# Raw Bass megakernel for layernorm, Mamba-2 mixer and routed-LoRA FFN, with hand-placed semaphores on five engine streams

A Trainium2 kernel in raw Bass, reviewed for correctness before it was run.

## The reference

~~~python
import numpy as np
import jax
import jax.numpy as jnp
def _softmax(x, axis=-1):
    return jax.nn.softmax(x, axis=axis)
def _gelu(x):
    return jax.nn.gelu(x, approximate=True)
def _silu(x):
    return jax.nn.silu(x)
def _sigmoid(x):
    return jax.nn.sigmoid(x)
def _layernorm(x, axis=-1, eps=1e-05):
    m = jnp.mean(x, axis=axis, keepdims=True)
    v = jnp.var(x, axis=axis, keepdims=True)
    return (x - m) / jnp.sqrt(v + eps)
def _scatter_add(tgt, idx, src, axis=0):
    return tgt.at[idx].add(src)
def _segment_sum(src, seg, n):
    return jax.ops.segment_sum(src, seg, n)
kernel_name = 'mk_prb_d1_jaxref_r8_eed30f'
def setup_inputs(seed: int=0):
    np.random.seed(seed)
    _w = jnp.asarray
    def _L0_attn_setup():
        import jax, jax.numpy as jnp
        import numpy as np
        HID = 512
        H = 128
        P = 64
        N = 128
        G = 8
        K = 4
        CH = 128
        INTER = H * P
        CONV_DIM = INTER + 2 * G * N
        PROJ = INTER + CONV_DIM + H
        EPS = 1e-05
        def segsum(x):
            T = x.shape[-1]
            xe = jnp.repeat(x[..., None], T, axis=-1)
            strict = jnp.tril(jnp.ones((T, T), bool), -1)
            s = jnp.cumsum(jnp.where(strict, xe, 0.0), axis=-2)
            keep = jnp.tril(jnp.ones((T, T), bool), 0)
            return jnp.where(keep, s, -jnp.inf)
        def _mamba2(hidden_states, in_proj_w, conv_w, conv_b, dt_bias, A_log, D, norm_weight, out_proj_w):
            b, L, _ = hidden_states.shape
            nchunk = L // CH
            proj = hidden_states @ in_proj_w.T
            gate, hBC, dt = jnp.split(proj, [INTER, INTER + CONV_DIM], axis=-1)
            xp = jnp.pad(hBC.transpose(0, 2, 1), ((0, 0), (0, 0), (K - 1, 0)))
            xc = jax.lax.conv_general_dilated(xp, conv_w, (1,), 'VALID', feature_group_count=CONV_DIM, dimension_numbers=('NCW', 'OIW', 'NCW'))
            hBC = jax.nn.silu((xc + conv_b[None, :, None]).transpose(0, 2, 1))
            hs, Bx, Cx = jnp.split(hBC, [INTER, INTER + G * N], axis=-1)
            A = -jnp.exp(A_log)
            dt = jax.nn.softplus(dt + dt_bias)
            hs = hs.reshape(b, L, H, P)
            rep = H // G
            Bm = jnp.tile(Bx.reshape(b, L, G, N), (1, 1, rep, 1))
            Cm = jnp.tile(Cx.reshape(b, L, G, N), (1, 1, rep, 1))
            D_res = D[None, None, :, None] * hs
            X = (hs * dt[..., None]).reshape(b, nchunk, CH, H, P)
            A_dt = (A[None, None, :] * dt).reshape(b, nchunk, CH, H).transpose(0, 3, 1, 2)
            Bc = Bm.reshape(b, nchunk, CH, H, N)
            Cc = Cm.reshape(b, nchunk, CH, H, N)
            A_cs = jnp.cumsum(A_dt, axis=-1)
            Lmat = jnp.exp(segsum(A_dt))
            Gm = jnp.einsum('bclhn,bcshn->bclsh', Cc, Bc)
            M = Gm * Lmat.transpose(0, 2, 3, 4, 1)
            Y_diag = jnp.einsum('bclsh,bcshp->bclhp', M, X)
            decay_states = jnp.exp(A_cs[..., -1:] - A_cs)
            B_decay = Bc * decay_states.transpose(0, 2, 3, 1)[..., None]
            states = jnp.einsum('bclhn,bclhp->bchpn', B_decay, X)
            states = jnp.concatenate([jnp.zeros_like(states[:, :1]), states], axis=1)
            A_last = jnp.pad(A_cs[..., -1], ((0, 0), (0, 0), (1, 0)))
            decay_chunk = jnp.exp(segsum(A_last)).transpose(0, 3, 2, 1)
            new_states = jnp.einsum('bzjh,bzhpn->bjhpn', decay_chunk, states)
            prev_states = new_states[:, :-1]
            sdo = jnp.exp(A_cs).transpose(0, 2, 3, 1)
            Y_off = jnp.einsum('bclhn,bchpn->bclhp', Cc, prev_states) * sdo[..., None]
            y = (Y_diag + Y_off).reshape(b, L, H, P) + D_res
            scan_out = y.reshape(b, L, INTER)
            xg = scan_out * jax.nn.silu(gate)
            xr = xg.reshape(b, L, G, INTER // G)
            xr = xr * jax.lax.rsqrt(jnp.mean(xr * xr, axis=-1, keepdims=True) + EPS)
            normed = xr.reshape(b, L, INTER) * norm_weight
            return normed @ out_proj_w.T
        key = jax.random.key(seed)
        ks = jax.random.split(key, 6)
        b, L = (2, 256)
        hidden_states = jax.random.normal(ks[0], (b, L, HID), jnp.float32)
        in_proj_w = jax.random.normal(ks[1], (PROJ, HID), jnp.float32) * HID ** (-0.5)
        conv_w = jax.random.normal(ks[2], (CONV_DIM, 1, K), jnp.float32) * 0.2
        conv_b = jax.random.normal(ks[3], (CONV_DIM,), jnp.float32) * 0.02
        dt_bias = jnp.ones((H,), jnp.float32)
        A_log = jnp.log(jnp.arange(1, H + 1, dtype=jnp.float32))
        D = jnp.ones((H,), jnp.float32)
        norm_weight = jnp.ones((INTER,), jnp.float32)
        out_proj_w = jax.random.normal(ks[4], (HID, INTER), jnp.float32) * INTER ** (-0.5)
        return dict(hidden_states=hidden_states, in_proj_w=in_proj_w, conv_w=conv_w, conv_b=conv_b, dt_bias=dt_bias, A_log=A_log, D=D, norm_weight=norm_weight, out_proj_w=out_proj_w)
    _L0_attn_in = _L0_attn_setup()
    def _L0_ffn_setup():
        import jax, jax.numpy as jnp
        import numpy as np
        RANKS = (8, 16, 32, 64)
        TOPK = 1
        SCALING = 1.0 / 4
        key = jax.random.key(seed)
        ks = jax.random.split(key, 7)
        D_IN, D_OUT, MAX_R, N_RANKS = (512, 512, 64, len(RANKS))
        B_, S_ = (4, 256)
        return {'hidden_states': jax.random.normal(ks[0], (B_, S_, D_IN), jnp.float32), 'W': jax.random.normal(ks[1], (D_OUT, D_IN), jnp.float32) * 0.02, 'b': jax.random.normal(ks[2], (D_OUT,), jnp.float32) * 0.02, 'A': jax.random.normal(ks[3], (MAX_R, D_IN), jnp.float32) * 0.02, 'B': jnp.zeros((D_OUT, MAX_R), jnp.float32) + jax.random.normal(ks[4], (D_OUT, MAX_R), jnp.float32) * 0.02, 'gate_w': jax.random.normal(ks[5], (N_RANKS, D_IN), jnp.float32) * 0.02, 'gate_b': jax.random.normal(ks[6], (N_RANKS,), jnp.float32) * 0.02}
    _L0_ffn_in = _L0_ffn_setup()
    _d = {'L0_attn_hidden_states': _L0_attn_in['hidden_states'], 'L0_attn_in_proj_w': _L0_attn_in['in_proj_w'], 'L0_attn_conv_w': _L0_attn_in['conv_w'], 'L0_attn_conv_b': _L0_attn_in['conv_b'], 'L0_attn_dt_bias': _L0_attn_in['dt_bias'], 'L0_attn_A_log': _L0_attn_in['A_log'], 'L0_attn_D': _L0_attn_in['D'], 'L0_attn_norm_weight': _L0_attn_in['norm_weight'], 'L0_attn_out_proj_w': _L0_attn_in['out_proj_w'], 'L0_ffn_W': _L0_ffn_in['W'], 'L0_ffn_b': _L0_ffn_in['b'], 'L0_ffn_A': _L0_ffn_in['A'], 'L0_ffn_B': _L0_ffn_in['B'], 'L0_ffn_gate_w': _L0_ffn_in['gate_w'], 'L0_ffn_gate_b': _L0_ffn_in['gate_b']}
    _x0 = _d['L0_attn_hidden_states']
    _d['L0_attn_hidden_states'] = jax.random.normal(jax.random.fold_in(jax.random.key(seed), 1), (2, 512, 512), dtype=_x0.dtype)
    del _x0
    return _d
def reference(L0_attn_hidden_states, L0_attn_in_proj_w, L0_attn_conv_w, L0_attn_conv_b, L0_attn_dt_bias, L0_attn_A_log, L0_attn_D, L0_attn_norm_weight, L0_attn_out_proj_w, L0_ffn_W, L0_ffn_b, L0_ffn_A, L0_ffn_B, L0_ffn_gate_w, L0_ffn_gate_b):
    def _L0_attn_ref(hidden_states, in_proj_w, conv_w, conv_b, dt_bias, A_log, D, norm_weight, out_proj_w):
        import jax, jax.numpy as jnp
        import numpy as np
        HID = 512
        H = 128
        P = 64
        N = 128
        G = 8
        K = 4
        CH = 128
        INTER = H * P
        CONV_DIM = INTER + 2 * G * N
        PROJ = INTER + CONV_DIM + H
        EPS = 1e-05
        def segsum(x):
            T = x.shape[-1]
            xe = jnp.repeat(x[..., None], T, axis=-1)
            strict = jnp.tril(jnp.ones((T, T), bool), -1)
            s = jnp.cumsum(jnp.where(strict, xe, 0.0), axis=-2)
            keep = jnp.tril(jnp.ones((T, T), bool), 0)
            return jnp.where(keep, s, -jnp.inf)
        def _mamba2(hidden_states, in_proj_w, conv_w, conv_b, dt_bias, A_log, D, norm_weight, out_proj_w):
            b, L, _ = hidden_states.shape
            nchunk = L // CH
            proj = hidden_states @ in_proj_w.T
            gate, hBC, dt = jnp.split(proj, [INTER, INTER + CONV_DIM], axis=-1)
            xp = jnp.pad(hBC.transpose(0, 2, 1), ((0, 0), (0, 0), (K - 1, 0)))
            xc = jax.lax.conv_general_dilated(xp, conv_w, (1,), 'VALID', feature_group_count=CONV_DIM, dimension_numbers=('NCW', 'OIW', 'NCW'))
            hBC = jax.nn.silu((xc + conv_b[None, :, None]).transpose(0, 2, 1))
            hs, Bx, Cx = jnp.split(hBC, [INTER, INTER + G * N], axis=-1)
            A = -jnp.exp(A_log)
            dt = jax.nn.softplus(dt + dt_bias)
            hs = hs.reshape(b, L, H, P)
            rep = H // G
            Bm = jnp.tile(Bx.reshape(b, L, G, N), (1, 1, rep, 1))
            Cm = jnp.tile(Cx.reshape(b, L, G, N), (1, 1, rep, 1))
            D_res = D[None, None, :, None] * hs
            X = (hs * dt[..., None]).reshape(b, nchunk, CH, H, P)
            A_dt = (A[None, None, :] * dt).reshape(b, nchunk, CH, H).transpose(0, 3, 1, 2)
            Bc = Bm.reshape(b, nchunk, CH, H, N)
            Cc = Cm.reshape(b, nchunk, CH, H, N)
            A_cs = jnp.cumsum(A_dt, axis=-1)
            Lmat = jnp.exp(segsum(A_dt))
            Gm = jnp.einsum('bclhn,bcshn->bclsh', Cc, Bc)
            M = Gm * Lmat.transpose(0, 2, 3, 4, 1)
            Y_diag = jnp.einsum('bclsh,bcshp->bclhp', M, X)
            decay_states = jnp.exp(A_cs[..., -1:] - A_cs)
            B_decay = Bc * decay_states.transpose(0, 2, 3, 1)[..., None]
            states = jnp.einsum('bclhn,bclhp->bchpn', B_decay, X)
            states = jnp.concatenate([jnp.zeros_like(states[:, :1]), states], axis=1)
            A_last = jnp.pad(A_cs[..., -1], ((0, 0), (0, 0), (1, 0)))
            decay_chunk = jnp.exp(segsum(A_last)).transpose(0, 3, 2, 1)
            new_states = jnp.einsum('bzjh,bzhpn->bjhpn', decay_chunk, states)
            prev_states = new_states[:, :-1]
            sdo = jnp.exp(A_cs).transpose(0, 2, 3, 1)
            Y_off = jnp.einsum('bclhn,bchpn->bclhp', Cc, prev_states) * sdo[..., None]
            y = (Y_diag + Y_off).reshape(b, L, H, P) + D_res
            scan_out = y.reshape(b, L, INTER)
            xg = scan_out * jax.nn.silu(gate)
            xr = xg.reshape(b, L, G, INTER // G)
            xr = xr * jax.lax.rsqrt(jnp.mean(xr * xr, axis=-1, keepdims=True) + EPS)
            normed = xr.reshape(b, L, INTER) * norm_weight
            return normed @ out_proj_w.T
        return _mamba2(hidden_states, in_proj_w, conv_w, conv_b, dt_bias, A_log, D, norm_weight, out_proj_w)
    def _L0_ffn_ref(hidden_states, W, b, A, B, gate_w, gate_b):
        import jax, jax.numpy as jnp
        import numpy as np
        RANKS = (8, 16, 32, 64)
        TOPK = 1
        SCALING = 1.0 / 4
        bsz, seq, d_in = hidden_states.shape
        out = jnp.einsum('bsd,od->bso', hidden_states, W) + b
        x = hidden_states.reshape(-1, d_in)
        scores = x @ gate_w.T + gate_b
        probs = jax.nn.softmax(scores, axis=-1)
        routing_weights, selected = jax.lax.top_k(probs, TOPK)
        routing_weights = routing_weights / jnp.sum(routing_weights, axis=-1, keepdims=True)
        lora_outputs = jnp.stack([x @ A[:r, :].T @ B[:, :r].T for r in RANKS], axis=1)
        sel = jnp.take_along_axis(lora_outputs, selected[:, :, None], axis=1)
        final = jnp.sum(sel * routing_weights[:, :, None], axis=1)
        return out + final.reshape(bsz, seq, -1)
    x = L0_attn_hidden_states
    xn = _layernorm(x, axis=-1)
    x = x + _L0_attn_ref(xn, L0_attn_in_proj_w, L0_attn_conv_w, L0_attn_conv_b, L0_attn_dt_bias, L0_attn_A_log, L0_attn_D, L0_attn_norm_weight, L0_attn_out_proj_w) + _L0_ffn_ref(xn, L0_ffn_W, L0_ffn_b, L0_ffn_A, L0_ffn_B, L0_ffn_gate_w, L0_ffn_gate_b)
    return x
_drawn_inputs = setup_inputs
def setup_inputs(seed=0):
    import zlib
    import numpy as np
    out = dict(_drawn_inputs(seed))
    spreads = {'L0_attn_dt_bias': (1.0, 0.2), 'L0_attn_D': (1.0, 0.2), 'L0_attn_norm_weight': (1.0, 0.2)}
    factors = {'L0_attn_A_log': 3.372, 'L0_ffn_b': 4.398, 'L0_ffn_gate_w': 2.808, 'L0_ffn_gate_b': 8.0}
    for name, (base, spread) in spreads.items():
        noise = np.random.default_rng([zlib.crc32(name.encode()), seed]).standard_normal(out[name].shape)
        drawn = base * np.exp(spread * noise) if base else spread * noise
        out[name] = jnp.asarray(drawn.astype(out[name].dtype))
    for name, factor in factors.items():
        out[name] = (out[name] * factor).astype(out[name].dtype)
    return out
~~~

## The kernel

A first version; none has passed the check yet.

The kernel computes x + mixer(layernorm(x)) + ffn(layernorm(x)) for two batches of 512 tokens in one launch. A per-batch prologue does layernorm, the transposed activations, the FFN with its masked LoRA, softplus for dt and the decay cumsum. Eight group slots then build causal C·B tables, and 64 two-head steps run as a software pipeline of depth three. Projections use float32r high/low splits in three products to keep near-fp32 accuracy, the scan treats the whole sequence as one chunk, and the semaphores passed to `start` are biased by `CR` so that their waits for a step before the first are already met.

~~~python
from contextlib import ExitStack
import numpy as np
import concourse.bass as bass
from concourse import mybir
F32 = mybir.dt.float32
F32R = mybir.dt.float32r
ALU = mybir.AluOpType
ACT = mybir.ActivationFunctionType
AXX = mybir.AxisListType.X
P = 128
NB, L, HID = 2, 512, 512
HEADS, HD, STATE, GROUPS, TAPS = 128, 64, 128, 8, 4
INTER = HEADS * HD
GN = GROUPS * STATE
KT = HID // P
NJ = L // P
STEPS = INTER // P
PER_GROUP = STEPS // GROUPS
EPS = 1e-5
RANKS = (8, 16, 32, 64)
MAXR = RANKS[-1]
NR = len(RANKS)
AG = MAXR + NR
TRI = [L - P * j for j in range(NJ)]
OFF = [sum(TRI[:j]) for j in range(NJ)]
TRIW = sum(TRI)
UNITS = 2 * GROUPS + STEPS
LOADS = GROUPS + STEPS
NPAR = 7
SERIES = [1.0 / (2 * k + 1) for k in range(8)]
PRO_ACT, PRO_POOL, PRO_PE = 6, 5, 6
PRO_DVE_VAR = 2 * NJ + 1
PRO_DVE_XN = PRO_DVE_VAR + NJ
PRO_DVE_XT = PRO_DVE_XN + NJ
PRO_DVE_SC = PRO_DVE_XT + 5
PRO_DVE_ABS = PRO_DVE_SC + 2
PRO_DVE_UM = PRO_DVE_ABS + 17
PRO_DVE_CS = PRO_DVE_UM + 16
PRO_DVE_UT = PRO_DVE_CS + 1
PRO_DVE = PRO_DVE_UT + NJ + 2 * NJ
CONST = 10
CR = 4
def mixer_kernel(nc, x, w_step, w_bc, w_dt, w_out, par, headpar, w_ffn, w_ag, w_b, b_ffn, b_gate, out):
    with ExitStack() as ctx:
        def sb(name, shape, dt=F32):
            return ctx.enter_context(nc.sbuf_tensor(name, shape, dt))
        def sem(name):
            return ctx.enter_context(nc.semaphore(name))
        cs_dram = nc.dram_tensor("cs_rows", [NB, HEADS, L], F32, kind="Internal").ap()
        ident = sb("ident", [P, P])
        causal = sb("causal", [P, P])
        ones = sb("ones", [P, L])
        par_sb = sb("par_sb", [P, UNITS, NPAR])
        hp = sb("hp", [P, 2])
        nA = sb("nA", [P, 2])
        w_b_sb = sb("w_b_sb", [MAXR, HID])
        b_row = sb("b_row", [P, HID])
        bg_row = sb("bg_row", [P, NR])
        minus_half = sb("minus_half", [P, NJ])
        xTh = sb("xTh", [P, KT, L], F32R)
        xTl = sb("xTl", [P, KT, L], F32R)
        gt = sb("gt", [P, GROUPS, TRIW])
        tab = sb("tab", [P, STEPS, 2, NJ, 2])
        acc = sb("acc", [P, NJ, HID])
        raw = sb("raw", [P, 2, 2 * KT * P])
        wh = sb("wh", [P, 2, 2 * KT * P], F32R)
        wl = sb("wl", [P, 2, 2 * KT * P], F32R)
        raw_o = sb("raw_o", [P, 2, HID])
        wn = sb("wn", [P, HID])
        woh = sb("woh", [P, 2, HID], F32R)
        wol = sb("wol", [P, 2, HID], F32R)
        cs_row = sb("cs_row", [P, 2, 2, L])
        mt = sb("mt", [P, 2, 2, TRIW])
        st = sb("st", [P, 2, 2, NJ, 2])
        stp = sb("stp", [P, 2, NPAR])
        hb = sb("hb", [P, 2, L + TAPS - 1])
        cv = sb("cv", [P, 2, L])
        th = sb("th", [P, 2, L])
        h2 = sb("h2", [P, 2, L])
        xt = sb("xt", [P, 2, NJ, P])
        tg = sb("tg", [P, L])
        sg = sb("sg", [P, 2, L])
        y1 = sb("y1", [P, L])
        xg = sb("xg", [P, 2, L])
        xh = sb("xh", [P, 2, L], F32R)
        xl = sb("xl", [P, 2, L], F32R)
        sq = sb("sq", [P, 2, L])
        sqa = sb("sqa", [P, L])
        ms = sb("ms", [P, NJ])
        rr = sb("rr", [P, NJ])
        rr2 = sb("rr2", [P, NJ])
        gflat = gt[:, :, :].rearrange("p g c -> p (g c)")
        xin = gflat[:, 0:NJ * HID].rearrange("p (j d) -> p j d", j=NJ)
        xn = gflat[:, NJ * HID:2 * NJ * HID].rearrange("p (j d) -> p j d", j=NJ)
        raw_f = mt[:, :, :, :].rearrange("p a b c -> p (a b c)")[:, 0:KT * HID]
        whf = wh[:, :, :].rearrange("p a c -> p (a c)")
        wlf = wl[:, :, :].rearrange("p a c -> p (a c)")
        stats = sb("stats", [P, NJ, 6])
        mv = sb("mv", [P, NJ, 2])
        ve = sb("ve", [P, NJ])
        rstd = sb("rstd", [P, NJ])
        ag = sb("ag", [P, NJ, AG])
        sc = sb("sc", [P, NJ, NR])
        smax = sb("smax", [P, NJ])
        eq = sb("eq", [P, NJ, NR])
        ex = sb("ex", [P, NJ, NR])
        se = sb("se", [P, NJ])
        rse = sb("rse", [P, NJ])
        pr = sb("pr", [P, NJ, NR])
        psel = sb("psel", [P, NJ])
        rpsel = sb("rpsel", [P, NJ])
        msk = sb("msk", [P, NR, NJ])
        seen = sb("seen", [P, NR, NJ])
        um = sb("um", [P, NJ, MAXR])
        uT = sb("uT", [MAXR, L])
        dv, dm, dab, de = cv[:, 0], cv[:, 1], th[:, 0], th[:, 1]
        dz, dw, dh, dden = sg[:, 0], sg[:, 1], y1[:, :], xg[:, 0]
        dtT, csT = xg[:, 1], sq[:, 0]
        def bank(name):
            return ctx.enter_context(nc.psum_tensor(name, [P, L], F32))
        bo = [bank(f"bo{j}") for j in range(NJ)]
        bh, bg, bt, by = bank("bh"), bank("bg"), bank("bt"), bank("by")
        ld_const = sem("ld_const")
        const_ok = sem("const_ok")
        waited = sem("waited")
        ld_x, ld_pw = sem("ld_x"), sem("ld_pw")
        ld_raw = [sem(f"ld_raw{i}") for i in range(2)]
        ld_rawo = [sem(f"ld_rawo{i}") for i in range(2)]
        ld_cs = [sem(f"ld_cs{i}") for i in range(2)]
        st_cs, st_out = sem("st_cs"), sem("st_out")
        pv, pa, pp, pe_ = sem("pro_dve"), sem("pro_act"), sem("pro_pool"), sem("pro_pe")
        a_hev, a_th, a_tg, a_ex, a_xh, a_sq, a_wh, a_g = (sem(n) for n in (
            "a_hev", "a_th", "a_tg", "a_ex", "a_xh", "a_sq", "a_wh", "a_g"))
        p_tap, p_wl, p_stp, p_st, p_wn, p_woh, p_wol, p_xl, p_sqa, p_zero, p_rr = (sem(n) for n in (
            "p_tap", "p_wl", "p_stp", "p_st", "p_wn", "p_woh", "p_wol", "p_xl", "p_sqa", "p_zero", "p_rr"))
        v_tap, v_h2, v_y1, v_xg, v_sg, v_d, v_m, v_x, v_g, v_ms, v_rr, v_acc = (sem(n) for n in (
            "v_tap", "v_h2", "v_y1", "v_xg", "v_sg", "v_d", "v_m", "v_x", "v_g", "v_ms", "v_rr", "v_acc"))
        t_b, t_c, t_gm, t_hs, t_g, t_t, t_y, t_out, t_ss = (sem(n) for n in (
            "t_b", "t_c", "t_gm", "t_hs", "t_g", "t_t", "t_y", "t_out", "t_ss"))
        def did(n, per=1, k=None):
            return n * per + (CR + (per if k is None else k))
        def landed(n, u):
            return n * 8 + (16 - 8 * u)
        def apart(eng):
            eng.sem_inc(waited, 1)
        def start(eng, sems):
            for s in sems:
                eng.sem_inc(s, CR)
        def slots(eng, b, slot, group_end):
            last = b * GROUPS + (GROUPS - 1)
            for m in (-2, -1, 0, 1):
                slot(b, m, m % 2, m, (m - 2) % PER_GROUP, b * GROUPS, False)
            with eng.Fori(0, GROUPS - 1) as r:
                for u in range(2):
                    slot(b, r * PER_GROUP + (2 + u), u, 2, u, b * GROUPS + r, u == 0)
                with eng.Fori(1, PER_GROUP // 2) as q:
                    for u in range(2):
                        slot(b, r * PER_GROUP + q * 2 + (2 + u), u, 2, q * 2 + u, b * GROUPS + r, False)
                group_end(b, b * GROUPS + r, 1)
            for m in range(STEPS + 2 - PER_GROUP, STEPS + 2):
                slot(b, m, m % 2, m, (m - 2) % PER_GROUP, last, m == STEPS + 2 - PER_GROUP)
            group_end(b, last, 0)
        def no_end(b, g, more):
            pass
        def has(m, k):
            return 0 <= m + k < STEPS
        def groups(eng, b, slot):
            slot(b, -1, 1, -1)
            slot(b, 0, 0, 0)
            with eng.Fori(0, GROUPS // 2 - 1) as q:
                for u in range(2):
                    slot(b, q * 2 + (1 + u), (1 + u) % 2, 1)
            slot(b, GROUPS - 1, (GROUPS - 1) % 2, GROUPS - 1)
            slot(b, GROUPS, 0, GROUPS)
        def bc(ap, j=NJ, n=HD):
            return ap.unsqueeze(3).broadcast_to([P, j, 2, n])
        block = ctx.enter_context(nc.Block())
        @block.sync
        def _(sp):
            sp.dma_start(par_sb[:, :, :], par).then_inc(ld_const, 16)
            sp.dma_start(hp[:, :], headpar).then_inc(ld_const, 16)
            sp.dma_start(w_b_sb[:, :], w_b).then_inc(ld_const, 16)
            sp.dma_start(b_row[:, :], b_ffn.unsqueeze(0).broadcast_to([P, HID])).then_inc(ld_const, 16)
            sp.dma_start(bg_row[:, :], b_gate.unsqueeze(0).broadcast_to([P, NR])).then_inc(ld_const, 16)
            def load_pair(b, n, par_, src):
                sp.wait_ge(p_wl, did(b * LOADS + (n - 2)))
                sp.dma_start(raw[:, par_, :], src).then_inc(ld_raw[par_], 16)
            def group_slot(b, g, u, at):
                if at + 1 < GROUPS:
                    load_pair(b, g + 1, (u + 1) % 2, w_bc[bass.ds(g + 1, 1)].rearrange("a p c -> p (a c)"))
            def slot(b, m, u, at, kk, grp, first):
                if has(at, 2):
                    load_pair(b, m + (2 + GROUPS), u, w_step[bass.ds(m + 2, 1)].rearrange("a p c -> p (a c)"))
                if has(at, 0):
                    sp.wait_ge(p_wol, did(b * STEPS + (m - 2)))
                    sp.dma_start(raw_o[:, u, :],
                                 w_out[bass.ds(m, 1)].rearrange("a p c -> p (a c)")).then_inc(ld_rawo[u], 16)
                if has(at, 1):
                    sp.wait_ge(v_d, did(b * STEPS + (m - 1), 2))
                    sp.dma_start(
                        cs_row[:, (u + 1) % 2, :, :].rearrange("p h l -> p (h l)"),
                        cs_dram[bass.ds(b, 1), bass.ds(m * 2 + 2, 2), :].rearrange("a h l -> a (h l)")
                        .broadcast_to([P, 2 * L])).then_inc(ld_cs[(u + 1) % 2], 16)
            with sp.Fori(0, NB) as b:
                sp.wait_ge(v_m, did(b * STEPS - 1, 2))
                sp.dma_start(xin, x[bass.ds(b, 1)].rearrange("a (j p) d -> p (a j) d", p=P)).then_inc(ld_x, 16)
                sp.wait_ge(t_y, did(b * STEPS - 1))
                sp.dma_start(raw_f, w_ffn).then_inc(ld_pw, 16)
                sp.wait_ge(p_wol, did(b * STEPS - 1))
                sp.dma_start(raw_o[:, 0, :], w_dt).then_inc(ld_pw, 16)
                sp.dma_start(raw_o[:, 1, 0:KT * AG], w_ag).then_inc(ld_pw, 16)
                groups(sp, b, group_slot)
                sp.wait_ge(pv, b * PRO_DVE + PRO_DVE_CS)
                sp.dma_start(cs_dram[bass.ds(b, 1)].rearrange("a h l -> h (a l)"), csT).then_inc(st_cs, 16)
                sp.wait_ge(st_cs, b * 16 + 16)
                apart(sp)
                slots(sp, b, slot, no_end)
                sp.wait_ge(v_acc, did(b * GROUPS + (GROUPS - 1)))
                sp.dma_start(out[bass.ds(b, 1)].rearrange("a (j p) d -> p (a j) d", p=P), acc[:, :, :])\
                    .then_inc(st_out, 16)
            sp.wait_ge(st_out, NB * 16 + 16)
        @block.scalar
        def _(act):
            start(act, (a_hev, a_th, a_tg, a_ex, a_xh, a_sq, a_wh, a_g))
            act.wait_ge(ld_const, 80)
            act.activation(nA[:, 0:1], hp[:, 1:2], ACT.Exp).then_inc(const_ok, 1)
            def split_hi(b, n, u):
                act.wait_ge(ld_raw[u], landed(b * LOADS + n, u))
                act.activation(wh[:, u, :], raw[:, u, :], ACT.Copy).then_inc(a_wh, 1)
            def evacuate(b, un, u, src):
                act.wait_ge(v_tap, did(b * UNITS + (un - 2), 3))
                act.activation(hb[:, u, TAPS - 1:], src[:, :], ACT.Copy).then_inc(a_hev, 1)
            def tanh_conv(b, un, u):
                act.wait_ge(v_tap, did(b * UNITS + un, 3))
                act.wait_ge(v_h2, did(b * UNITS + (un - 2)))
                act.activation(th[:, u, :], cv[:, u, :], ACT.Tanh, scale=0.5).then_inc(a_th, 1)
            def group_slot(b, g, u, at):
                if 0 <= at < GROUPS:
                    act.wait_ge(t_b, did(b * GROUPS + g))
                    evacuate(b, g * 2, 0, bh)
                    act.wait_ge(t_c, did(b * GROUPS + g))
                    evacuate(b, g * 2 + 1, 1, bg)
                if 1 <= at:
                    act.wait_ge(t_gm, did(b * GROUPS + (g - 1)))
                    for j in range(NJ - 1):
                        e = act.activation(gt[:, bass.ds(g - 1, 1), OFF[j] + P:OFF[j] + TRI[j]]
                                           .rearrange("p a c -> p (a c)"),
                                           bo[j][:, P:TRI[j]], ACT.Copy, scale=0.25)
                    e.then_inc(a_g, 1)
                if 0 <= at < GROUPS:
                    tanh_conv(b, g * 2, 0)
                    tanh_conv(b, g * 2 + 1, 1)
                if at + 1 < GROUPS:
                    if at >= 1:
                        act.wait_ge(t_c, did(b * GROUPS + (g - 1)))
                    else:
                        act.wait_ge(pe_, b * PRO_PE + PRO_PE)
                    split_hi(b, g + 1, (u + 1) % 2)
            def decays(b, m, u, h):
                act.wait_ge(v_d, did(b * STEPS + m, 2, h + 1))
                act.activation(mt[:, u, h, :], mt[:, u, h, :], ACT.Exp).then_inc(a_ex, 1)
            def slot(b, m, u, at, kk, grp, first):
                if has(at, 0):
                    decays(b, m, u, 0)
                    act.wait_ge(t_hs, did(b * STEPS + m))
                    evacuate(b, m + 2 * GROUPS, u, bh)
                    decays(b, m, u, 1)
                    tanh_conv(b, m + 2 * GROUPS, u)
                if has(at, -1):
                    act.wait_ge(v_xg, did(b * STEPS + (m - 1)))
                    act.wait_ge(t_out, did(b * STEPS + (m - 3)))
                    act.activation(xh[:, 1 - u, :], xg[:, 1 - u, :], ACT.Copy).then_inc(a_xh, 1)
                if has(at, 0):
                    act.wait_ge(t_g, did(b * STEPS + m))
                    act.wait_ge(v_sg, did(b * STEPS + (m - 1)))
                    act.activation(tg[:, :], bg[:, :], ACT.Tanh, scale=0.5).then_inc(a_tg, 1)
                if has(at, -1):
                    act.wait_ge(p_sqa, did(b * STEPS + (m - 3)))
                    act.activation(sq[:, 1 - u, :], xg[:, 1 - u, :], ACT.Square).then_inc(a_sq, 1)
                if has(at, 2):
                    if at >= 0:
                        act.wait_ge(t_g, did(b * STEPS + m))
                    else:
                        act.wait_ge(t_c, did(b * GROUPS + (GROUPS + m)))
                    split_hi(b, m + (2 + GROUPS), u)
            with act.Fori(0, NB) as b:
                act.wait_ge(pe_, b * PRO_PE + 1)
                for j in range(NJ):
                    e = act.activation(xTh[:, :, P * j:P * (j + 1)],
                                       bo[j][:, :].rearrange("p (k t) -> p k t", k=KT), ACT.Copy)
                e.then_inc(pa, 1)
                act.wait_ge(ld_pw, b * 48 + 48)
                act.wait_ge(t_g, did(b * STEPS - 1))
                act.wait_ge(t_out, did(b * STEPS - 1))
                act.activation(whf, raw_f, ACT.Copy).then_inc(pa, 1)
                act.activation(woh[:, 0, :], raw_o[:, 0, :], ACT.Copy).then_inc(pa, 1)
                act.activation(woh[:, 1, 0:KT * AG], raw_o[:, 1, 0:KT * AG], ACT.Copy).then_inc(pa, 1)
                act.wait_ge(pv, b * PRO_DVE + PRO_DVE_ABS)
                act.activation(de, dab, ACT.Exp, scale=-1.0).then_inc(pa, 1)
                act.wait_ge(pv, b * PRO_DVE + PRO_DVE_SC)
                act.activation(ex[:, :, :], sc[:, :, :], ACT.Exp).then_inc(pa, 1)
                groups(act, b, group_slot)
                slots(act, b, slot, no_end)
        @block.gpsimd
        def _(pool):
            start(pool, (p_tap, p_wl, p_stp, p_st, p_wn, p_woh, p_wol, p_xl, p_sqa, p_zero, p_rr))
            pool.sem_inc(st_out, 16)
            pool.memset(ident[:, :], 0.0).then_inc(const_ok, 1)
            pool.memset(causal[:, :], 1.0).then_inc(const_ok, 1)
            pool.memset(ones[:, :], 1.0).then_inc(const_ok, 1)
            pool.memset(minus_half[:, :], -0.5).then_inc(const_ok, 1)
            pool.memset(hb[:, :, 0:TAPS - 1], 0.0).then_inc(const_ok, 1)
            pool.memset(sqa[:, :], 0.0).then_inc(p_zero, 1)
            pool.wait_ge(const_ok, 6)
            pool.affine_select(out=ident[:, :], in_=ident[:, :], compare_op=ALU.not_equal, fill=1.0, base=0,
                               pattern=[[-1, P]], channel_multiplier=1).then_inc(const_ok, 1)
            pool.affine_select(out=causal[:, :], in_=causal[:, :], compare_op=ALU.is_ge, fill=0.0, base=0,
                               pattern=[[1, P]], channel_multiplier=-1).then_inc(const_ok, 1)
            pool.tensor_scalar(nA[:, 1:2], nA[:, 0:1], -1.0, 1.0, ALU.mult, ALU.mult).then_inc(const_ok, 1)
            def split_lo(b, n, u):
                pool.wait_ge(a_wh, did(b * LOADS + n))
                pool.tensor_tensor(wl[:, u, :], raw[:, u, :], wh[:, u, :].bitcast(F32), ALU.subtract)\
                    .then_inc(p_wl, 1)
            def unit_params(b, un, u, dst_free=None):
                pool.wait_ge(v_tap, did(b * UNITS + (un - 2), 3))
                apart(pool)
                pool.tensor_copy(stp[:, u, :], par_sb[:, bass.ds(un, 1), :].rearrange("p a c -> p (a c)"))\
                    .then_inc(p_stp, 1)
            def first_tap(b, un, u):
                pool.wait_ge(a_hev, did(b * UNITS + un))
                pool.wait_ge(v_h2, did(b * UNITS + (un - 2)))
                pool.wait_ge(p_stp, did(b * UNITS + un))
                apart(pool)
                pool.tensor_scalar(cv[:, u, :], hb[:, u, TAPS - 1:], stp[:, u, TAPS - 1:TAPS],
                                   stp[:, u, TAPS:TAPS + 1], ALU.mult, ALU.add).then_inc(p_tap, 1)
            def group_slot(b, g, u, at):
                if 0 <= at < GROUPS:
                    unit_params(b, g * 2, 0)
                    unit_params(b, g * 2 + 1, 1)
                    first_tap(b, g * 2, 0)
                    first_tap(b, g * 2 + 1, 1)
                if at + 1 < GROUPS:
                    split_lo(b, g + 1, (u + 1) % 2)
            def slot(b, m, u, at, kk, grp, first):
                if has(at, 0):
                    first_tap(b, m + 2 * GROUPS, u)
                if has(at, -1):
                    pool.wait_ge(ld_rawo[1 - u], landed(b * STEPS + (m - 1), 1 - u))
                    pool.wait_ge(p_wol, did(b * STEPS + (m - 2)))
                    apart(pool)
                    pool.tensor_scalar(wn[:, :], raw_o[:, 1 - u, :], stp[:, 1 - u, 6:7], 1.0, ALU.mult, ALU.mult)\
                        .then_inc(p_wn, 1)
                    pool.wait_ge(p_wn, did(b * STEPS + (m - 1)))
                    pool.wait_ge(t_out, did(b * STEPS + (m - 3)))
                    apart(pool)
                    pool.tensor_scalar(woh[:, 1 - u, :], wn[:, :], 1.0, 1.0, ALU.mult, ALU.mult)\
                        .then_inc(p_woh, 1)
                    pool.wait_ge(p_woh, did(b * STEPS + (m - 1)))
                    pool.tensor_tensor(wol[:, 1 - u, :], wn[:, :], woh[:, 1 - u, :].bitcast(F32), ALU.subtract)\
                        .then_inc(p_wol, 1)
                if has(at, -2):
                    pool.wait_ge(a_sq, did(b * STEPS + (m - 2)))
                    pool.wait_ge(p_sqa, did(b * STEPS + (m - 3)))
                    pool.tensor_tensor(sqa[:, :], sqa[:, :], sq[:, u, :], ALU.add).then_inc(p_sqa, 1)
                if has(at, -1):
                    pool.wait_ge(a_xh, did(b * STEPS + (m - 1)))
                    pool.tensor_tensor(xl[:, 1 - u, :], xg[:, 1 - u, :], xh[:, 1 - u, :].bitcast(F32),
                                       ALU.subtract).then_inc(p_xl, 1)
                if has(at, 1):
                    if has(at, -1):
                        pool.wait_ge(v_y1, did(b * STEPS + (m - 1)))
                        pool.wait_ge(v_x, did(b * STEPS + (m - 1)))
                    else:
                        pool.wait_ge(v_x, did(b * STEPS - 1))
                        pool.wait_ge(pv, b * PRO_DVE + PRO_DVE)
                    unit_params(b, m + (2 * GROUPS + 1), 1 - u)
                    apart(pool)
                    pool.tensor_copy(st[:, 1 - u].rearrange("p a j h -> p (a j h)"),
                                     tab[:, bass.ds(m + 1, 1)].rearrange("p s a j h -> p (s a j h)"))\
                        .then_inc(p_st, 1)
                if has(at, 2):
                    split_lo(b, m + (2 + GROUPS), u)
            def group_end(b, g, more):
                pool.wait_ge(t_ss, did(g))
                apart(pool)
                pool.memset(sqa[:, :], 0.0).then_inc(p_zero, 1)
                pool.wait_ge(p_zero, did(g) + 1)
                pool.wait_ge(v_ms, did(g))
                pool.tensor_tensor(rr[:, :], ms[:, :], minus_half[:, :], ALU.pow).then_inc(p_rr, 1)
            pool.wait_ge(p_zero, CR + 1)
            pool.wait_ge(ld_const, 80)
            pool.tensor_scalar(par_sb[:, :, 5:6], par_sb[:, :, 5:6], 0.5, 1.0, ALU.mult, ALU.mult)\
                .then_inc(const_ok, 1)
            pool.wait_ge(const_ok, CONST)
            with pool.Fori(0, NB) as b:
                pool.wait_ge(ld_x, b * 16 + 16)
                pool.wait_ge(st_out, b * 16 + 16)
                for j in range(NJ):
                    e = pool.tensor_tensor(acc[:, j, :], xin[:, j, :], b_row[:, :], ALU.add)
                e.then_inc(pp, 1)
                pool.wait_ge(pv, b * PRO_DVE + PRO_DVE_VAR)
                pool.tensor_tensor(rstd[:, :], ve[:, :], minus_half[:, :], ALU.pow).then_inc(pp, 1)
                pool.wait_ge(pa, b * PRO_ACT + 4)
                pool.tensor_tensor(wlf, raw_f, whf.bitcast(F32), ALU.subtract).then_inc(pp, 1)
                pool.tensor_tensor(wol[:, 0, :], raw_o[:, 0, :], woh[:, 0, :].bitcast(F32), ALU.subtract)\
                    .then_inc(pp, 1)
                pool.tensor_tensor(wol[:, 1, 0:KT * AG], raw_o[:, 1, 0:KT * AG],
                                   woh[:, 1, 0:KT * AG].bitcast(F32), ALU.subtract).then_inc(pp, 1)
                groups(pool, b, group_slot)
                slots(pool, b, slot, group_end)
        @block.tensor
        def _(pe):
            start(pe, (t_b, t_c, t_gm, t_hs, t_g, t_t, t_y, t_out, t_ss))
            pe.wait_ge(const_ok, CONST)
            def three(dst, lhs, rhs, stop=True):
                pairs = [(lhs[a], rhs[c]) for a, c in ((0, 0), (0, 1), (1, 0))]
                for n, (a, c) in enumerate(pairs):
                    for k in range(KT):
                        mm = pe.matmul(dst, a(k), c(k), start=(n == 0 and k == 0),
                                       stop=(stop and n == 2 and k == KT - 1))
                return mm
            def weights(w, u, kind):
                return lambda k: w[:, u, (kind * KT + k) * P:(kind * KT + k + 1) * P]
            def tokens(t, j=None):
                return lambda k: t[:, k, :] if j is None else t[:, k, P * j:P * (j + 1)]
            def project(dst, u, kind):
                return three(dst[:, :], (weights(wh, u, kind), weights(wl, u, kind)), (tokens(xTh), tokens(xTl)))
            def group_slot(b, g, u, at):
                if 0 <= at < GROUPS:
                    pe.wait_ge(p_wl, did(b * LOADS + g))
                    if at >= 1:
                        pe.wait_ge(a_hev, did(b * UNITS + (g * 2 - 2)))
                    else:
                        pe.wait_ge(pv, b * PRO_DVE + PRO_DVE)
                    project(bh, u, 0).then_inc(t_b, 1)
                    if at >= 1:
                        pe.wait_ge(a_hev, did(b * UNITS + (g * 2 - 1)))
                    project(bg, u, 1).then_inc(t_c, 1)
                if at >= 1:
                    pe.wait_ge(v_h2, did(b * UNITS + (g * 2 - 1)))
                    pe.wait_ge(a_g, did(b * GROUPS + (g - 2)))
                    pe.wait_ge(v_g, did(b * GROUPS + (g - 2)))
                    for j in range(NJ):
                        mm = pe.matmul(bo[j][:, 0:TRI[j]], h2[:, 0, P * j:P * (j + 1)], h2[:, 1, P * j:L],
                                       start=True, stop=True)
                    mm.then_inc(t_gm, 1)
            def slot(b, m, u, at, kk, grp, first):
                v = 1 - u
                if has(at, 0):
                    pe.wait_ge(p_wl, did(b * LOADS + (m + GROUPS)))
                    pe.wait_ge(a_hev, did(b * UNITS + (m + (2 * GROUPS - 1))))
                    project(bh, u, 0).then_inc(t_hs, 1)
                if has(at, -1):
                    pe.wait_ge(v_m, did(b * STEPS + (m - 1), 2))
                    pe.wait_ge(v_x, did(b * STEPS + (m - 1)))
                    pe.wait_ge(v_y1, did(b * STEPS + (m - 2)))
                    pe.wait_ge(v_ms, did(grp - 1))
                    for j in range(NJ):
                        for h in range(2):
                            mm = pe.matmul(by[HD * h:HD * (h + 1), P * j:L], xt[:, v, j, HD * h:HD * (h + 1)],
                                           mt[:, v, h, OFF[j]:OFF[j] + TRI[j]], start=(j == 0),
                                           stop=(j == NJ - 1))
                    mm.then_inc(t_y, 1)
                if has(at, 0):
                    if at == 0:
                        pe.wait_ge(a_hev, did(b * UNITS + (2 * GROUPS - 1)))
                    pe.wait_ge(v_sg, did(b * STEPS + (m - 1)))
                    project(bg, u, 1).then_inc(t_g, 1)
                if has(at, -2):
                    pe.wait_ge(p_xl, did(b * STEPS + (m - 2)))
                    pe.wait_ge(p_wol, did(b * STEPS + (m - 2)))
                    if first:
                        pe.wait_ge(v_acc, did(grp - 1))
                        pe.wait_ge(a_g, did(b * GROUPS + (GROUPS - 1)))
                        pe.wait_ge(v_g, did(b * GROUPS + (GROUPS - 1)))
                    for j in range(NJ):
                        for n, (a, c) in enumerate(((xh, woh), (xh, wol), (xl, woh))):
                            mm = pe.matmul(bo[j][:, :], a[:, u, P * j:P * (j + 1)], c[:, u, :],
                                           start=(first and n == 0), stop=False, skip_group_check=True)
                    mm.then_inc(t_out, 1)
                if has(at, 0):
                    pe.wait_ge(v_h2, did(b * UNITS + (m + 2 * GROUPS)))
                    pe.wait_ge(v_x, did(b * STEPS + (m - 1)))
                    for j in range(NJ):
                        mm = pe.transpose(bt[:, P * j:P * (j + 1)], h2[:, u, P * j:P * (j + 1)], ident[:, :])
                    mm.then_inc(t_t, 1)
            def group_end(b, g, more):
                pe.wait_ge(p_sqa, did(g * PER_GROUP + (PER_GROUP - 1)))
                pe.wait_ge(v_y1, did(g * PER_GROUP + (PER_GROUP - 1 + more)))
                for j in range(NJ):
                    mm = pe.matmul(by[:, j:j + 1], sqa[:, P * j:P * (j + 1)], ones[:, 0:1], start=True, stop=True)
                mm.then_inc(t_ss, 1)
            with pe.Fori(0, NB) as b:
                pe.wait_ge(v_acc, did(b * GROUPS - 1))
                pe.wait_ge(pv, b * PRO_DVE + PRO_DVE_XN)
                for j in range(NJ):
                    for k in range(KT):
                        mm = pe.transpose(bo[j][:, P * k:P * (k + 1)], xn[:, j, P * k:P * (k + 1)], ident[:, :])
                mm.then_inc(pe_, 1)
                pe.wait_ge(pv, b * PRO_DVE + PRO_DVE_XT)
                pe.wait_ge(pp, b * PRO_POOL + PRO_POOL)
                pe.wait_ge(a_hev, did(b * UNITS - 1))
                for j in range(NJ):
                    mm = three(bh[:, AG * j:AG * (j + 1)], (tokens(xTh, j), tokens(xTl, j)),
                               tuple((lambda k, w=w: w[:, 1, AG * k:AG * (k + 1)]) for w in (woh, wol)))
                mm.then_inc(pe_, 1)
                pe.wait_ge(v_sg, did(b * STEPS - 1))
                three(bg[:, :], tuple((lambda k, w=w: w[:, 0, P * k:P * (k + 1)]) for w in (woh, wol)),
                      (tokens(xTh), tokens(xTl))).then_inc(pe_, 1)
                for j in range(NJ):
                    three(bo[j][:, :], (tokens(xTh, j), tokens(xTl, j)),
                          tuple((lambda k, w=w: w[:, HID * k:HID * (k + 1)]) for w in (whf, wlf)), stop=False)
                pe.wait_ge(pv, b * PRO_DVE + PRO_DVE_UM)
                pe.wait_ge(v_x, did(b * STEPS - 1))
                apart(pe)
                for j in range(NJ):
                    mm = pe.transpose(bt[0:MAXR, P * j:P * (j + 1)], um[:, j, :], ident[:, :])
                mm.then_inc(pe_, 1)
                pe.wait_ge(pv, b * PRO_DVE + PRO_DVE_UT)
                for j in range(NJ):
                    mm = pe.matmul(bo[j][:, :], uT[:, P * j:P * (j + 1)], w_b_sb[:, :], start=False, stop=True)
                mm.then_inc(pe_, 1)
                pe.wait_ge(pv, b * PRO_DVE + PRO_DVE_CS)
                pe.wait_ge(v_ms, did(b * GROUPS - 1))
                for dst, src in ((bt, csT), (by, dtT)):
                    for j in range(NJ):
                        mm = pe.transpose(dst[:, P * j:P * (j + 1)], src[:, P * j:P * (j + 1)], ident[:, :])
                mm.then_inc(pe_, 1)
                groups(pe, b, group_slot)
                slots(pe, b, slot, group_end)
        @block.vector
        def _(dve):
            start(dve, (v_tap, v_h2, v_y1, v_xg, v_sg, v_d, v_m, v_x, v_g, v_ms, v_rr, v_acc))
            dve.wait_ge(const_ok, CONST)
            def taps(b, un, u):
                dve.wait_ge(p_tap, did(b * UNITS + un))
                for k in range(TAPS - 1):
                    if k:
                        dve.wait_ge(v_tap, did(b * UNITS + un, TAPS - 1, k))
                    dve.scalar_tensor_tensor(out=cv[:, u, :], in0=hb[:, u, k:k + L], scalar=stp[:, u, k:k + 1],
                                             in1=cv[:, u, :], op0=ALU.mult, op1=ALU.add).then_inc(v_tap, 1)
            def silu_conv(b, un, u):
                dve.wait_ge(a_th, did(b * UNITS + un))
                dve.scalar_tensor_tensor(out=h2[:, u, :], in0=th[:, u, :], scalar=1.0, in1=cv[:, u, :],
                                         op0=ALU.add, op1=ALU.mult).then_inc(v_h2, 1)
            def group_slot(b, g, u, at):
                if 0 <= at < GROUPS:
                    taps(b, g * 2, 0)
                    taps(b, g * 2 + 1, 1)
                if at >= 1:
                    dve.wait_ge(a_g, did(b * GROUPS + (g - 1)))
                    for j in range(NJ):
                        i = dve.scalar_tensor_tensor(
                            out=gt[:, bass.ds(g - 1, 1), OFF[j]:OFF[j] + P].rearrange("p a c -> p (a c)"),
                            in0=bo[j][:, 0:P], scalar=0.25, in1=causal[:, :], op0=ALU.mult, op1=ALU.mult)
                    i.then_inc(v_g, 1)
                if 0 <= at < GROUPS:
                    silu_conv(b, g * 2, 0)
                    silu_conv(b, g * 2 + 1, 1)
            def exponents(b, m, u, h):
                for j in range(NJ):
                    i = dve.tensor_scalar(mt[:, u, h, OFF[j]:OFF[j] + TRI[j]], cs_row[:, u, h, P * j:L],
                                          st[:, u, 0, j, h:h + 1], 0.0, ALU.add, ALU.min)
                i.then_inc(v_d, 1)
            def masked(b, m, u, h, kk):
                dve.wait_ge(a_ex, did(b * STEPS + m, 2, h + 1))
                dve.tensor_tensor(mt[:, u, h, :], mt[:, u, h, :],
                                  gt[:, bass.ds(kk, 1), :].rearrange("p a c -> p (a c)"),
                                  ALU.mult).then_inc(v_m, 1)
            def slot(b, m, u, at, kk, grp, first):
                v = 1 - u
                if at == 0:
                    dve.wait_ge(a_g, did(b * GROUPS + (GROUPS - 1)))
                    dve.wait_ge(v_g, did(b * GROUPS + (GROUPS - 1)))
                if has(at, 0):
                    dve.wait_ge(ld_cs[u], landed(b * STEPS + m, u))
                    dve.wait_ge(p_st, did(b * STEPS + m))
                    dve.wait_ge(t_y, did(b * STEPS + (m - 2)))
                    exponents(b, m, u, 0)
                    exponents(b, m, u, 1)
                    masked(b, m, u, 0, kk)
                    taps(b, m + 2 * GROUPS, u)
                if has(at, -1):
                    dve.wait_ge(t_y, did(b * STEPS + (m - 1)))
                    dve.scalar_tensor_tensor(out=y1[:, :], in0=h2[:, v, :], scalar=stp[:, v, 5:6], in1=by[:, :],
                                             op0=ALU.mult, op1=ALU.add).then_inc(v_y1, 1)
                    dve.wait_ge(v_y1, did(b * STEPS + (m - 1)))
                    dve.wait_ge(p_xl, did(b * STEPS + (m - 3)))
                    dve.wait_ge(a_sq, did(b * STEPS + (m - 3)))
                    dve.tensor_tensor(xg[:, v, :], y1[:, :], sg[:, v, :], ALU.mult).then_inc(v_xg, 1)
                if has(at, 0):
                    dve.wait_ge(t_t, did(b * STEPS + (m - 2)))
                    silu_conv(b, m + 2 * GROUPS, u)
                    dve.wait_ge(a_tg, did(b * STEPS + m))
                    dve.scalar_tensor_tensor(out=sg[:, u, :], in0=tg[:, :], scalar=1.0, in1=bg[:, :],
                                             op0=ALU.add, op1=ALU.mult).then_inc(v_sg, 1)
                    masked(b, m, u, 1, kk)
                    dve.wait_ge(t_t, did(b * STEPS + m))
                    dve.wait_ge(t_y, did(b * STEPS + (m - 2)))
                    dve.tensor_tensor(xt[:, u, :, :].rearrange("p j (h c) -> p j h c", h=2),
                                      bt[:, :].rearrange("p (j h c) -> p j h c", j=NJ, h=2),
                                      bc(st[:, u, 1, :, :]), ALU.mult).then_inc(v_x, 1)
            def group_end(b, g, more):
                dve.wait_ge(t_ss, did(g))
                dve.tensor_scalar(ms[:, :], by[:, 0:NJ], 0.25 / (INTER // GROUPS), EPS, ALU.mult, ALU.add)\
                    .then_inc(v_ms, 1)
                dve.wait_ge(p_rr, did(g))
                dve.tensor_scalar(rr2[:, :], rr[:, :], 0.5, None, ALU.mult).then_inc(v_rr, 1)
                dve.wait_ge(v_rr, did(g))
                dve.wait_ge(t_out, did(g * PER_GROUP + (PER_GROUP - 1)))
                for j in range(NJ):
                    i = dve.scalar_tensor_tensor(out=acc[:, j, :], in0=bo[j][:, :], scalar=rr2[:, j:j + 1],
                                                 in1=acc[:, j, :], op0=ALU.mult, op1=ALU.add)
                i.then_inc(v_acc, 1)
            def prologue(b):
                done = [0]
                def tick(ins):
                    done[0] += 1
                    ins.then_inc(pv, 1)
                def link(ins):
                    tick(ins)
                    dve.wait_ge(pv, b * PRO_DVE + done[0])
                dve.wait_ge(ld_x, b * 16 + 16)
                for j in range(NJ):
                    tick(dve.bn_stats(stats[:, j, :], xin[:, j, :]))
                dve.wait_ge(pv, b * PRO_DVE + done[0])
                apart(dve)
                for j in range(NJ):
                    tick(dve.bn_aggr(mv[:, j, :], stats[:, j, :]))
                dve.wait_ge(pv, b * PRO_DVE + done[0])
                link(dve.tensor_scalar(ve[:, :], mv[:, :, 1], EPS, None, ALU.add))
                assert done[0] == PRO_DVE_VAR
                dve.wait_ge(pp, b * PRO_POOL + 2)
                for j in range(NJ):
                    link(dve.tensor_scalar(xn[:, j, :], xin[:, j, :], mv[:, j, 0:1], rstd[:, j:j + 1],
                                           ALU.subtract, ALU.mult))
                assert done[0] == PRO_DVE_XN
                dve.wait_ge(pa, b * PRO_ACT + 1)
                for j in range(NJ):
                    link(dve.tensor_tensor(xTl[:, :, P * j:P * (j + 1)],
                                           bo[j][:, :].rearrange("p (k t) -> p k t", k=KT),
                                           xTh[:, :, P * j:P * (j + 1)].bitcast(F32), ALU.subtract))
                assert done[0] == PRO_DVE_XT
                dve.wait_ge(pe_, b * PRO_PE + 2)
                link(dve.tensor_copy(ag[:, :, :].rearrange("p j c -> p (j c)"), bh[:, 0:NJ * AG]))
                link(dve.tensor_tensor(sc[:, :, :], ag[:, :, MAXR:AG],
                                       bg_row[:, :].unsqueeze(1).broadcast_to([P, NJ, NR]), ALU.add))
                link(dve.tensor_reduce(smax[:, :], sc[:, :, :], AXX, ALU.max))
                over_r = lambda t: t.unsqueeze(2).broadcast_to([P, NJ, NR])
                link(dve.tensor_tensor(eq[:, :, :], sc[:, :, :], over_r(smax[:, :]), ALU.is_equal))
                link(dve.tensor_tensor(sc[:, :, :], sc[:, :, :], over_r(smax[:, :]), ALU.subtract))
                assert done[0] == PRO_DVE_SC
                dve.wait_ge(pe_, b * PRO_PE + 3)
                dve.wait_ge(a_th, did(b * UNITS - 1))
                dve.wait_ge(a_sq, did(b * STEPS - 1))
                dve.wait_ge(p_xl, did(b * STEPS - 1))
                dve.wait_ge(p_sqa, did(b * STEPS - 1))
                dve.wait_ge(p_st, did(b * STEPS - 1))
                link(dve.tensor_scalar(dv, bg[:, :], hp[:, 0:1], None, ALU.add))
                link(dve.scalar_tensor_tensor(out=dab, in0=dv, scalar=-1.0, in1=dv, op0=ALU.mult, op1=ALU.max))
                assert done[0] == PRO_DVE_ABS
                link(dve.tensor_scalar(dm, dv, 0.0, None, ALU.max))
                dve.wait_ge(pa, b * PRO_ACT + PRO_ACT)
                link(dve.tensor_reduce(se[:, :], ex[:, :, :], AXX, ALU.add))
                link(dve.reciprocal(rse[:, :], se[:, :]))
                link(dve.tensor_tensor(pr[:, :, :], ex[:, :, :], over_r(rse[:, :]), ALU.mult))
                link(dve.tensor_reduce(psel[:, :], pr[:, :, :], AXX, ALU.max))
                link(dve.reciprocal(rpsel[:, :], psel[:, :]))
                link(dve.tensor_tensor(msk[:, 0, :], psel[:, :], rpsel[:, :], ALU.mult))
                link(dve.tensor_copy(seen[:, 1, :], eq[:, :, 0]))
                for n in range(2, NR):
                    link(dve.tensor_tensor(seen[:, n, :], seen[:, n - 1, :], eq[:, :, n - 1], ALU.max))
                for n in range(1, NR):
                    link(dve.scalar_tensor_tensor(out=msk[:, n, :], in0=seen[:, n, :], scalar=0.0,
                                                  in1=msk[:, 0, :], op0=ALU.is_equal, op1=ALU.mult))
                for n, (lo, hi) in enumerate(zip((0, *RANKS), RANKS)):
                    link(dve.tensor_tensor(um[:, :, lo:hi], ag[:, :, lo:hi],
                                           msk[:, n, :].unsqueeze(2).broadcast_to([P, NJ, hi - lo]), ALU.mult))
                assert done[0] == PRO_DVE_UM
                link(dve.tensor_scalar(dden, de, 2.0, None, ALU.add))
                link(dve.reciprocal(dden, dden))
                link(dve.tensor_tensor(dz, de, dden, ALU.mult))
                link(dve.tensor_tensor(dw, dz, dz, ALU.mult))
                link(dve.tensor_scalar(dh, dw, SERIES[7], None, ALU.mult))
                for k in range(6, 0, -1):
                    link(dve.scalar_tensor_tensor(out=dh, in0=dh, scalar=SERIES[k], in1=dw, op0=ALU.add,
                                                  op1=ALU.mult))
                link(dve.scalar_tensor_tensor(out=dh, in0=dh, scalar=1.0, in1=dz, op0=ALU.add, op1=ALU.mult))
                link(dve.scalar_tensor_tensor(out=dw, in0=dh, scalar=2.0, in1=dm, op0=ALU.mult, op1=ALU.add))
                link(dve.tensor_scalar(dh, dw, nA[:, 1:2], None, ALU.mult))
                link(dve.tensor_tensor_scan(csT, ones[:, :], dh, 0.0, ALU.mult, ALU.add))
                link(dve.tensor_scalar(dtT, dw, 0.5, None, ALU.mult))
                assert done[0] == PRO_DVE_CS
                dve.wait_ge(pe_, b * PRO_PE + 4)
                link(dve.tensor_copy(uT[:, :], bt[0:MAXR, :]))
                assert done[0] == PRO_DVE_UT
                dve.wait_ge(pe_, b * PRO_PE + 5)
                for j in range(NJ):
                    link(dve.tensor_tensor(acc[:, j, :], bo[j][:, :], acc[:, j, :], ALU.add))
                dve.wait_ge(pe_, b * PRO_PE + 6)
                for kind, src, sign in ((0, bt, -1.0), (1, by, 1.0)):
                    for j in range(NJ):
                        link(dve.tensor_scalar(tab[:, :, kind, j, :],
                                               src[:, P * j:P * (j + 1)].rearrange("p (i h) -> p i h", h=2),
                                               sign, None, ALU.mult))
                assert done[0] == PRO_DVE
            with dve.Fori(0, NB) as b:
                prologue(b)
                groups(dve, b, group_slot)
                slots(dve, b, slot, group_end)
_HEADS = [h for i in range(STEPS) for h in (16 * (i // 8) + i % 8, 16 * (i // 8) + i % 8 + 8)]
_INS = ["x", "w_step", "w_bc", "w_dt", "w_out", "par", "headpar", "w_ffn", "w_ag", "w_b", "b_ffn", "b_gate"]
def kernel(**inputs):
    import concourse.bacc as bacc
    from concourse.bass_utils import run_bass_kernel_spmd as run
    np_ = {k.split("_", 1)[1]: np.asarray(v) for k, v in inputs.items()}
    at = {k: np_[k] for k in np_}
    w = at["attn_in_proj_w"]
    ch = np.concatenate([np.arange(HD) + HD * h for h in _HEADS])
    order = [(g + 2) % GROUPS for g in range(GROUPS)]
    def by_d(rows):
        return rows.reshape(-1, P, KT, P).transpose(0, 3, 2, 1)
    w_step = np.stack([by_d(w[INTER + ch]), by_d(w[ch])], axis=2)
    bch = np.concatenate([np.arange(STATE) + STATE * g for g in order])
    w_bc = np.stack([by_d(w[2 * INTER + bch]), by_d(w[2 * INTER + GN + bch])], axis=2)
    w_dt = by_d(w[2 * INTER + 2 * GN + np.array(_HEADS)])[0]
    conv = np.concatenate([at["attn_conv_w"][:, 0, :], at["attn_conv_b"][:, None]], axis=1)
    heads = np.stack([np.repeat(at["attn_D"], HD), at["attn_norm_weight"]], axis=1)
    bc_par = np.concatenate([conv[INTER:], np.zeros((2 * GN, 2), conv.dtype)], axis=1)
    bc_par = bc_par.reshape(2, GROUPS, STATE, NPAR)[:, order].transpose(1, 0, 2, 3).reshape(2 * GROUPS, P, NPAR)
    step_par = np.concatenate([conv[:INTER], heads], axis=1)[ch].reshape(STEPS, P, NPAR)
    rows_ag = np.concatenate([at["ffn_A"], at["ffn_gate_w"]], axis=0)
    given = dict(
        x=at["attn_hidden_states"],
        w_step=w_step.reshape(STEPS, P, -1), w_bc=w_bc.reshape(GROUPS, P, -1), w_dt=w_dt.reshape(P, -1),
        w_out=at["attn_out_proj_w"].T[ch].reshape(STEPS, P, HID),
        par=np.concatenate([bc_par, step_par], axis=0).transpose(1, 0, 2),
        headpar=np.stack([at["attn_dt_bias"], at["attn_A_log"]], axis=1)[_HEADS],
        w_ffn=at["ffn_W"].T.reshape(KT, P, HID).transpose(1, 0, 2).reshape(P, -1),
        w_ag=rows_ag.T.reshape(KT, P, AG).transpose(1, 0, 2).reshape(P, -1),
        w_b=at["ffn_B"].T, b_ffn=at["ffn_b"], b_gate=at["ffn_gate_b"],
    )
    nc = bacc.Bacc("TRN2", target_bir_lowering=False, num_devices=1)
    arrays, args = {}, []
    for name in _INS:
        a = np.ascontiguousarray(given[name])
        arrays[f"in_{name}"] = a
        args.append(nc.dram_tensor(f"in_{name}", a.shape, F32, kind="ExternalInput").ap())
    out = nc.dram_tensor("out_dram", (NB, L, HID), F32, kind="ExternalOutput").ap()
    mixer_kernel(nc, *args, out)
    r = run(nc, [arrays], core_ids=[0])
    return r.results[0]["out_dram"]
~~~

## The check

The check is the build for the chip, then a run in the instruction-level simulator with its race detector on. The run must end, and the outputs must be finite and agree with the reference within bounds. The ways it can end:

A. it passes
B. a data race: two accesses to the same memory (SBUF, PSUM or DRAM) that nothing orders, a PSUM bank conflict among them
C. a semaphore race: a wait that different increments can meet, or an increment or clear that is not ordered with a wait and can change what the wait sees
D. deadlock or hang: instructions wait on each other for ever, whether the build finds the cycle, the simulator stops, or the run times out
E. NaN or inf turns up in an output or on the way
F. wrong values: finite, but they differ from the reference by more than the check allows
G. a read of memory that was never written or still holds another tile's data, or an access out of bounds
H. the build refuses the kernel: no space, an operand or instruction that the hardware rules do not allow, or a check of the builder such as low-precision accumulation
I. the chip stops the program with an error

## The review, before the run

**Space.** The SBUF tiles sum to about 198.8 KB per partition, against roughly 208 KiB usable (the Trainium skill, "SBUF — State Buffer"). PSUM is exactly eight banks.

**Counts.**
- `pv`: 9, 13, 17, 22, 24, 41, 57, 58, 70, matching every assert. `pa` is 6, `pp` 5, `pe_` 6.
- `const_ok`: 6 before the first Pool wait, then 4 more, which equals `CONST`. `ld_const` is 5×16.
- `landed`: same-parity loads are 8n+16−8u. `LOADS`=72 and `STEPS`=64 are even, so parity survives the batch change.
- `did` never goes below 1: `did(-2, 3)` is 1.
- `p_zero` starts at CR+1, so `did(g) + 1` is right.
- `st_out` mixes a Pool increment of 16 with stores. Each store is ordered after Pool's earlier wait, so no wait is ambiguous.

**Deadlock.** In slot m, PE runs hs(m), y(m−1), gate(m), out(m−2), transpose(m). DVE needs `t_y(m-1)`, then `a_th(m)`, `a_tg(m)`, `t_t(m)`. Each depends only on earlier items of slot m or on older slots. `group_end` needs `v_y1` of step 8g+8, which DVE issues in slot 8g+9, before its own `group_end`. The last group passes `more`=0. The prologue chain closes too.

**PSUM.**
- `bh`: rewritten after `a_hev` of the previous unit.
- `bg`: ACT reads, then DVE through `a_tg`; PE waits for `v_sg`.
- `bt`: guarded by `v_x`.
- `by`: guarded by `v_y1` and, after the norm sums, by `v_ms, did(grp - 1)`.
- `bo`: ACT then DVE through `a_g`; PE waits for `a_g`, `v_g`, and for `v_acc` at `first`.
- The two heads in `by` open groups on different quadrants. The start at j=0 covers all 512 columns, so later j accumulate on set bits.

**Reused SBUF.**
- `xin`/`xn` inside `gt`: reload waits for the last `v_m`; gt writes follow `t_gm`, behind `pv` PRO_DVE and `pp` 5.
- `raw_f` inside `mt`: waits for the last `t_y`. DVE's first exponent follows `pe_` 2, which follows `pp` 5.
- `whf`/`wlf`: `split_hi` waits for `pe_` 6.
- `csT` in `sq[:, 0]`: the DRAM store is ordered before ACT's Square through `st_cs`, `ld_cs`, `v_d`.
- `dtT` and `dden` in `xg`, and the `cv`/`th` scratch: DVE waits for `a_th`, `a_sq`, `p_xl`, `p_sqa`.
- `stp[:, 1-u]`: waits for `v_tap`, `v_y1`, `v_x` of step m−1; Pool's own read is closed by `p_wn`.
- `st`, `xt`, `h2`, `xh`, `xl`, `woh`, `wol`: each waits for its reader two steps back.
- `acc`: the previous group's update reaches DVE through PE's `v_acc` wait and `t_out`.

Same-engine read-after-write is covered, among other ways, by `link`, `v_tap`, `v_y1`, `v_rr`, `v_g`, `p_wn`, `p_woh`, `p_stp`, `p_sqa`, `p_zero`, `const_ok` or a round trip through another engine.

**Layout.** Head h uses state group h mod 8. Step i carries heads of residue i mod 8, and `order` shifts the tables by two to match `kk=(m-2)%8`. Norm groups are 16 consecutive heads, or eight steps. Each doubled silu is undone: 0.25 on `gt`, 0.5 on D and dt, 0.25 in the mean, 0.5 in `rr2`.

**Uninitialised reads.** `gt` is filled by DVE (diagonal) and ACT (rest); j=3 has only a diagonal. The `hb` padding is zeroed once and never overwritten. `sqa` is zeroed at the start and after each group.

**Numerics.** `A_log` scaled by 3.372 gives |A| near 1.3e7 and cumsums near 1e10. Off-diagonal terms vanish for such heads. The diagonal needs `cs_row + st` to be exactly zero, hence an exact fp32 transpose; the pass-through through `ident` provides that. Small-|A| heads lose about 1e-4 relative. The softplus series error is at most about 1e-9. The exponent is clamped at zero, so nothing overflows.

**Least trust.** The `by` accumulation, whose `stop` covers only the last 128 columns with the group check left on, and builder acceptance generally: size-1 merges such as `"a h l -> h (a l)"`, register-valued waits, and `ALU.pow` on GpSimd. The exact diagonal cancellation comes next.

Chances: A 53%, B 11%, C 5%, D 5%, E 2%, F 9%, G 2%, H 12%, I 1%.
Forecast: A.

## The result

The version passed the check.

## Why

The run shows that this version built, ended, drew no race report and agreed with the reference. No earlier try and no run with a part left out is shown. The mechanisms below are read from the code, and every slip named is "not run".

**`by`, the least trusted bank.** The y matmuls use `start=(j == 0)`, and j=0 writes columns 0 to 511. The later, narrower j therefore add onto columns whose bits are already set. The two heads write partitions 0–63 and 64–127, which are different quadrants, so one head's start leaves the other's bits alone. The Trainium skill's page "PSUM — Partial Sum Buffer" gives the clearing range as bank × written quadrants. Had both heads shared a quadrant, the second start would have cleared the first head's bits too, and whether the first head's later blocks then add or overwrite would rest on how the second head's write sets those bits again (the page measures one bit per quadrant and column). The build and the simulator accepted a `stop` that covers only the last 128 columns.

**`by` shared with the norm sums.** `group_end` on PE overwrites four columns after `v_y1` at `g * PER_GROUP + (PER_GROUP - 1 + more)`. For group 0, the slot before it (m=9) has written y of step 8, so the wait must cover step 8, and `more` is 1. The last group has no such step and passes 0. With 1 there, PE in batch 0 would wait for step 64, whose y matmul stands later in PE's own stream, so it would hang. The next y waits `v_ms, did(grp - 1)`, which protects the sums until DVE has read them.

**Biased counts.** `did(n)` is n+5, and `start` supplies 4. The lowest case, `did(-2, 3)`, is 1. `p_zero` has one extra increment from the first memset, so `did(g) + 1` is 6 after group 0, exactly 4+1+1. Without the `+ 1`, the wait could pass before the group's own memset of `sqa` had finished.

**Scratch laid over pipeline buffers.** `csT` is `sq[:, 0]`, and ACT's first Square (m=1, slot 0) overwrites it. That Square needs `v_xg`, hence the exponents and `ld_cs`. SP issues the `ld_cs` loads only after `sp.wait_ge(st_cs, b * 16 + 16)`. PE's transposes of `csT` are closed by `pe_` 6 before DVE leaves the prologue. At the start of the next batch, DVE waits on `a_th`, `a_sq`, `p_xl`, `p_sqa` and `p_st` before it writes the scratch.

**`xTh`/`xTl` across batches.** ACT rewrites `xTh` after `pe_` 1, which PE signals behind all projections of the previous batch. DVE writes `xTl` only after `pa` 1.

**Exponents.** The clamp is `ALU.add, ALU.min` with 0.0. In the diagonal block, l<s gives a positive difference that, over at most 127 tokens, can reach the order of 1e9. Without the clamp, exp would be inf, and inf times the causal zero in `gt` is NaN. On the diagonal, `cs_row` and `st` both come from `csT`, one through DRAM and one through the fp32 transpose, so the difference is zero if the transpose passes values through unchanged. The agreement with the reference fits that.

**Group map.** Step i has heads of residue i mod 8. Table k holds group (k+2) mod 8, and `(m - 2) % PER_GROUP` selects group i mod 8. An `order` without the shift would give finite wrong values.

**Not settled.** The margin to the bounds is not shown. Nothing shown tells whether the `apart` increments are needed: no line waits on `waited`.

## On a chip

The pass does not settle float32r rounding, GpSimd `ALU.pow` or the activation tables on silicon; the skill pages measure exp up to 165 ULP off for inputs in [1,2), and nothing shown measures the other two here. The PSUM page also says that a fault in has_written bits or group flags gives wrong numbers without an error on the chip, so only a comparison there would confirm the `by` and `bo` accumulations.

## The review in hindsight

The forecast was right. The step that decided it was tracing the ends of the pipeline, not only its steady state: `more`=0 for the last group, `p_zero` starting one higher, `landed` keeping parity over 72 loads and 64 steps, and the scratch tiles traced to their readers in the previous batch.

The place it trusted least, the `by` accumulation with a partial `stop`, was accepted. Its own argument there, different quadrants and a j=0 start over all columns, already covered the values; what stayed open before the run was whether the tools would object.

One real gap is that the reuse of `xTh` and `xTl` across batches is not in its list, although every projection reads them. The order is there, through `pe_` 1 and `pa` 1, so the forecast did not suffer. It also states the clamp at zero in half a line, without saying that it is what keeps inf times zero out of the masked diagonal block.

## What to carry to other kernels

In a kernel with hand-placed semaphores, work out the counts at the first trip, at the last trip and across the outer loop, where a look-ahead wait may name a step that never comes. When a prologue borrows pipeline buffers, list each buffer's last reader in the previous trip and its first writer afterwards, and find the chain of waits between them. For matmul groups that share a PSUM bank, check in which quadrants each start clears the bits of the whole bank, and which columns its write then sets.
